# Two attention layers, each followed by a gated channel-mixing layer

A Trainium2 kernel in raw Bass, and a series of changes to it. Each change is traced through the code, then its result is given.

The kernel runs four batches of 512 tokens through two attention layers, `attention_a` and `attention_b`, each paired with a `Mixing` layer. `each_batch` pipelines the work, so the last trip, with `own` false, drains the attention of the final batch while the first three mixing batches run beside it, and `last_mixing` handles the fourth. The tensor engine writes products and transposes into the eight banks of `ps`, the scalar and vector engines evacuate them, and the Pool engine does part of the normalisation, the additions of the biases `boa` and `bob`, and the splitting of later weights. The scratch of `Mixing` reuses storage of other phases, such as the buffer that `split_later_weights` reads as `raw`. Within a block, order between queues, and between dependent instructions of one queue other than the tensor engine's, comes from counting semaphores, many of whose targets are computed by `nth` or from `k = self.f * B + b`.

## The inputs

The reference program's inputs, by name, type and shape:

~~~text
L0_attn_a_x: float32 [4, 512, 128]
L0_attn_a_Wq: float32 [128, 128]
L0_attn_a_bq: float32 [128]
L0_attn_a_Wk: float32 [128, 128]
L0_attn_a_bk: float32 [128]
L0_attn_a_Wv: float32 [128, 128]
L0_attn_a_bv: float32 [128]
L0_attn_a_Wo: float32 [128, 128]
L0_attn_a_bo: float32 [128]
L0_attn_b_Wqkv_w: float32 [3072, 128]
L0_attn_b_Wqkv_b: float32 [3072]
L0_attn_b_Wo_w: float32 [128, 1024]
L0_attn_b_Wo_b: float32 [128]
L0_attn_b_ghost: float32 [16]
L0_ffn_W_r: float32 [128, 128]
L0_ffn_W_k: float32 [128, 128]
L0_ffn_W_v: float32 [128, 128]
L0_ffn_mu_r: float32 [128]
L0_ffn_mu_k: float32 [128]
~~~

## The kernel

This version passes the check below. Parts that the changes do not touch are left out, as marked.

~~~python
from contextlib import ExitStack
import concourse.bass as bass
from concourse import mybir
F32 = mybir.dt.float32
F32R = mybir.dt.float32r
BF16 = mybir.dt.bfloat16
ALU = mybir.AluOpType
ACT = mybir.ActivationFunctionType
AX_X = mybir.AxisListType.X
P = 128
B = 4
S = 512
TILES = S // P
EPS = 1e-5
HEADS = 16
HD_A = P // HEADS
GROUP = 4
GROUPS = HEADS // GROUP
BLK = GROUP * HD_A
SCALE_A = HD_A ** -0.5
M_ROWS = 3 * BLK
HD_B = 64
PAIRS = HEADS // 2
SCALE_B = HD_B ** -0.5
CAUSAL = TILES * (TILES + 1) // 2 * P
ROW_AT = [P * i * (i + 1) // 2 for i in range(TILES + 1)]
COL_AT = [sum((TILES - k) * P for k in range(n)) for n in range(TILES + 1)]
UNITS = [(0,), (1,), (2, 3)]
# ... lines 29 to 31 left out
def each_batch(engine, batch):
    batch(0, False, True, True)
    with engine.Fori(1, B - 1) as b:
        batch(b, True, True, True)
    batch(B - 1, True, True, False)
    batch(B, True, False, False)
class Chip:
    def __init__(self, nc, ctx):
        self.nc, self.ctx = nc, ctx
    def sb(self, name, shape, dt=F32):
        return self.ctx.enter_context(self.nc.sbuf_tensor(name, shape, dt))
    def sems(self, *names):
        return [self.ctx.enter_context(self.nc.semaphore(n)) for n in names]
def memory(c):
    c.ps = c.ctx.enter_context(c.nc.psum_tensor("ps", [P, 8, 512], F32))
# ... lines 47 to 104 left out
def semaphores(c):
    c.first_loaded, c.ka_loaded, c.qa_loaded, c.va_loaded, c.x_loaded, c.boa_loaded, c.woa_loaded = c.sems(
        "first_loaded", "ka_loaded", "qa_loaded", "va_loaded", "x_loaded", "boa_loaded", "woa_loaded")
    c.wb_loaded, c.later_loaded, c.out_stored = c.sems("wb_loaded", "later_loaded", "out_stored")
    c.w_hi, c.w_lo, c.set_const, c.wb_scaled, c.wb_high, c.wb_low = c.sems(
        "w_hi", "w_lo", "set_const", "wb_scaled", "wb_high", "wb_low")
    c.ln_stats, c.ln_mean, c.ln_eps, c.ln_rstd, c.ln_xn, c.ln_turned = c.sems(
        "ln_stats", "ln_mean", "ln_eps", "ln_rstd", "ln_xn", "ln_turned")
# ... lines 113 to 182 left out
def later_loads(c, sp, d):
# ... lines 184 to 187 left out
    for dst, src in ((c.wr[:], d["wr"]), (c.wk[:], d["wk"]), (c.wv[:], d["wv"]), (c.mu[:], d["mu"]),
                     (c.ghost[:], d["ghost"].partition_broadcast(P)), (c.bob[:], d["bob"].partition_broadcast(P)),
                     (c.bvb[:], d["bvb"].partition_broadcast(P)),
                     (c.wob[:], d["wob"].rearrange("(h p) d -> p h d", p=P))):
        sp.dma_start(dst, src).then_inc(c.later_loaded, 16)
        n += 16
    sp.wait_ge(c.later_loaded, n)
def split_later_weights(c, pool):
    raw = c.v_b[:].rearrange("p t n -> p (t n)")
# ... lines 197 to 203 left out
    for n in range(3):
# ... lines 205 to 207 left out
        pool.tensor_tensor(c.wb_lo[:, w], raw[:, w], c.wb_hi[:, w].bitcast(F32), ALU.subtract)\
            .then_inc(c.wb_low, 1)
def ln_statistics(c, dve, l, b):
    k = l * B + b
# ... lines 212 to 234 left out
def ln_tensor(c, pe, l, b, bank):
    k = l * B + b
    for t in range(TILES):
        pe.wait_ge(c.ln_xn, nth(k, TILES, t + 1))
        mm = pe.transpose(c.ps[:, bank, t * P:(t + 1) * P], c.xn[:, t, :], c.ident[:])
    mm.then_inc(c.ln_turned, 1)
# ... lines 241 to 250 left out
class Mixing:
    def __init__(self, c, f):
# ... lines 253 to 259 left out
        self.dx, self.xr, self.xk, self.gated, self.relu_k, self.k_act, self.tanh_r = \
            [flat[:, n:n + S] for n in at]
    def norm_and_value(self, pe, b, prev=True, own=True):
        c, ps, k = self.c, self.c.ps, self.f * B + b
        if own:
            pe.wait_ge(c.r_tanh, k)
            ln_tensor(c, pe, self.l, b, 0)
        if prev:
            pe.wait_ge(c.kact_ok, k)
            for t in range(TILES):
                mm = pe.matmul(ps[:, 1, t * P:(t + 1) * P], self.k_act[:, t * P:(t + 1) * P], c.wv[:],
                               start=True, stop=True)
            mm.then_inc(c.v_ps, 1)
    def key_and_receptance(self, pe, b):
        c, ps, k = self.c, self.c.ps, self.f * B + b
        pe.wait_ge(c.gated_ok, k)
        pe.wait_ge(c.xk_ok, k + 1)
        pe.matmul(ps[:, 1, :], c.wk[:], self.xk, start=True, stop=True).then_inc(c.k_ps, 1)
        pe.wait_ge(c.xr_ok, k + 1)
        pe.wait_ge(c.xt_ok, k + 1)
        for t in range(TILES):
            mm = pe.matmul(ps[:, 0, t * P:(t + 1) * P], self.xr[:, t * P:(t + 1) * P], c.wr[:],
                           start=True, stop=True)
        mm.then_inc(c.r_ps, 1)
    def statistics(self, dve, b):
        if self.f == 0:
            dve.wait_ge(self.c.a_added, b + 1)
        else:
            dve.wait_ge(self.c.b_added, TILES * (b + 1))
        ln_statistics(self.c, dve, self.l, b)
# ... lines 290 to 319 left out
    def keep_input(self, act, b):
        c, ps, k = self.c, self.c.ps, self.f * B + b
        act.wait_ge(c.ln_turned, self.l * B + b + 1)
        act.wait_ge(c.xr_ok, k)
        act.activation(c.xt[:, 1:S + 1], ps[:, 0, :], ACT.Copy).then_inc(c.xt_ok, 1)
    def activations(self, act, b):
        c, ps, k = self.c, self.c.ps, self.f * B + b
        act.wait_ge(c.k_ps, k + 1)
        act.wait_ge(c.kact_ok, k)
        act.activation(self.relu_k, ps[:, 1, :], ACT.Relu).then_inc(c.k_relu, 1)
        act.wait_ge(c.k_relu, k + 1)
        act.wait_ge(c.v_ps, k)
        act.activation(self.k_act, self.relu_k, ACT.Square).then_inc(c.kact_ok, 1)
        act.wait_ge(c.r_ps, k + 1)
        act.wait_ge(c.gated_ok, k)
        act.activation(self.tanh_r, ps[:, 0, :], ACT.Tanh, scale=0.5).then_inc(c.r_tanh, 1)
    def pool(self, pool, b):
        ln_pool(self.c, pool, self.l, b)
# ... lines 338 to 342 left out
def last_mixing(c, f, out):
    mix, last = Mixing(c, f), B - 1
    with c.nc.Block() as block:
        @block.tensor
        def _(pe):
            mix.norm_and_value(pe, last)
            mix.key_and_receptance(pe, last)
            mix.norm_and_value(pe, B, own=False)
        @block.vector
        def _(dve):
            mix.statistics(dve, last)
            mix.vector(dve, last, more=False)
            mix.vector(dve, B, own=False, more=False)
        @block.scalar
        def _(act):
            mix.keep_input(act, last)
            mix.activations(act, last)
        @block.gpsimd
        def _(pool):
            mix.pool(pool, last)
        if out is not None:
            @block.sync
            def _(sp):
                mix.store(sp, out, (B - 2, B - 1))
                sp.wait_ge(c.out_stored, B * 16)
def attention_a(c, d):
    nc, ps = c.nc, c.ps
    MAXIMA = HEADS * TILES
    HALVES = HEADS * 2
    def k_stack(g, j):
        return c.stack[:, GROUP * (g % 2) + j, :]
    def q_stack(g):
        return c.q_stack[:, g % GROUPS, :]
    def probs(g, j):
        return c.probs[:, GROUP * (g % 2) + j, :]
    mix = Mixing(c, 0)
    VALUES_AT = (5, 8, 12, 15)
    MIX_AT = (6, 11)
    with nc.Block() as block:
        @block.tensor
        def _(pe):
# ... lines 384 to 386 left out
            def project_q(b, g):
                pe.wait_ge(c.ka_lo, nth(b, GROUPS, g + 1))
                three_passes(pe, ps[:, 7, :], (c.wqa_hi[:, g % GROUPS, :], c.wqa_lo[:, g % GROUPS, :]), (c.xn_hi[:], c.xn_lo[:]))\
                    .then_inc(c.qa_ps, 1)
            def project_values(b):
                pe.wait_ge(c.qa_lo, nth(b, GROUPS, 3))
                for t in range(TILES):
                    tok = slice(t * P, (t + 1) * P)
                    mm = three_passes(pe, ps[:, 7, tok], (c.xn_hi[:, tok], c.xn_lo[:, tok]),
                                      (c.wva_hi[:], c.wva_lo[:]))
                mm.then_inc(c.va_ps, 1)
# ... lines 398 to 446 left out
            def output_product(b):
                pe.wait_ge(c.at_sb, nth(b, 1, 0))
                for t in range(TILES):
                    mm = pe.matmul(ps[:, 7, t * P:(t + 1) * P], c.a_chan[:, t * P:(t + 1) * P], c.woa[:],
                                   start=True, stop=True)
                mm.then_inc(c.woa_ps, 1)
            def step(b, s, prev, own, more):
                if prev if s == 0 else own:
                    maxima_at = 2 if s == 3 else 1
                else:
                    maxima_at = None
                output_at = (6 if s == 3 else 4) if (own if s == 3 else prev) else None
                k_at, q_at = (9, 13) if s == 3 else (6, 11)
                following = own and (s < 3 or more)
                for i in range(16):
                    if own:
                        scores(b, s, i)
                    if own and prev and s == 3 and i == 0:
                        output_product(b)
                    if i == maxima_at:
                        if not own:
                            pe.wait_ge(c.oa_tok, nth(b, GROUPS, -3))
                        elif s == 2:
                            pe.wait_ge(c.va_ok, nth(b, 1, 1))
                        else:
                            pe.wait_ge(c.qa_lo, nth(b, GROUPS, s + 1))
                            if s == 3:
                                pe.wait_ge(c.a_added, nth(b, 1, 0))
                        turn_maxima(b, s - 1)
                    g, ti = divmod(16 * (s - 1) + i - 3, 16)
                    if own and g >= 0 or prev and g < 0:
                        scores_turned(b, g, ti)
                    if own and more and s == 3 and i == 4:
                        pe.wait_ge(c.m_set, nth(b, GROUPS, s))
                        ln_tensor(c, pe, 0, b + 1, 7)
                    if i == output_at:
                        if own and more and s == 3:
                            pe.wait_ge(c.xn_lo_ok, b + 2)
                        elif s == 0 or own:
                            pe.wait_ge(c.m_set, nth(b, GROUPS, s))
                        pe.wait_ge(c.oa_tok, nth(b, GROUPS, s - 3))
                        turn_output(b, s - 3)
                    if following and i == k_at:
                        pe.wait_ge(c.m_set, nth(b, GROUPS, s))
                        pe.wait_ge(c.qa_lo, nth(b, GROUPS, s + 1))
                        pe.wait_ge(c.oa_tok, nth(b, GROUPS, s - 2))
                        project_k(b, s + 1)
                    if following and i == q_at:
                        project_q(b, s + 1)
                    if (own if s >= 2 else prev) and i in VALUES_AT:
                        times_values(b, s - 2, VALUES_AT.index(i))
                    if own and s == 1 and i == 15:
                        project_values(b)
                    if not own and i == MIX_AT[0]:
                        mix.norm_and_value(pe, s, prev=s > 0)
                    if not own and i == MIX_AT[1]:
                        mix.key_and_receptance(pe, s)
                    if prev and s == 2 and i == 15:
                        if own:
                            pe.wait_ge(c.qa_lo, nth(b, GROUPS, 4))
                        turn_batch(b)
                if prev and not own and s == 2:
                    output_product(b)
            ln_tensor(c, pe, 0, 0, 7)
            pe.wait_ge(c.xn_lo_ok, 1)
            project_k(-1, 4)
            project_q(-1, 4)
            pe.wait_ge(c.woa_loaded, 16)
            def batch(b, prev, own, more):
                if not own:
                    pe.wait_ge(c.later_loaded, 8 * 16)
                for s in range(GROUPS if own else GROUPS - 1):
                    step(b, s, prev, own, more)
            each_batch(pe, batch)
        @block.vector
        def _(dve):
            def k_low(b, g):
                rows = slice(BLK, 2 * BLK)
                dve.wait_ge(c.ka_hi, nth(b, GROUPS, g + 1))
                dve.scalar_tensor_tensor(out=c.k_group[rows, :], in0=ps[rows, 7, :], scalar=c.bka[rows, g % GROUPS:g % GROUPS + 1],
                                         in1=c.k_group[rows, :].bitcast(F32), op0=ALU.add, op1=ALU.subtract)\
                   .then_inc(c.ka_lo, 1)
            def q_low(b, g):
                rows = slice(2 * BLK, 3 * BLK)
                dve.wait_ge(c.qa_hi, nth(b, GROUPS, g + 1))
                dve.scalar_tensor_tensor(out=q_stack(g)[rows, :], in0=ps[rows, 7, :],
                                         scalar=c.bqa[rows, g % GROUPS:g % GROUPS + 1], in1=q_stack(g)[rows, :].bitcast(F32),
                                         op0=ALU.add, op1=ALU.subtract).then_inc(c.qa_lo, 1)
            def mask_keys(b, g):
                dve.wait_ge(c.ka_lo, nth(b, GROUPS, g + 1))
                dve.wait_ge(c.t_ps, nth(b, HALVES, 8 * (g - 2) + 2))
                dve.tensor_scalar(k_stack(g, 0), c.k_group[:].bitcast(F32), c.head_mask[:, 0:1], None,
                                  ALU.mult).then_inc(c.km_dve, 1)
            def maximum(b, g, i):
                j, qt = divmod(i, TILES)
                n = 16 * g + i
                dve.wait_ge(c.n_ps, nth(b, MAXIMA, n + 1))
                if i == 0:
                    dve.wait_ge(c.m_lo, nth(b, GROUPS, g))
                dve.tensor_reduce(c.neg_max[:, j, qt:qt + 1], ps[:, n % 2, :], AX_X, ALU.max, negate=True)\
                   .then_inc(c.n_max, 1)
            def split_maxima(b, g):
                nm = c.neg_max[:].rearrange("p j t -> p t j")
                dve.wait_ge(c.n_max, nth(b, MAXIMA, 16 * g + 16))
                dve.wait_ge(c.m_turned, nth(b, GROUPS, g))
                dve.tensor_copy(c.max_cols[:, :, 0:GROUP, 0].bitcast(F32R), nm).then_inc(c.m_hi, 1)
                dve.wait_ge(c.m_hi, nth(b, GROUPS, g + 1))
                dve.tensor_tensor(c.max_cols[:, :, 0:GROUP, 1], nm, c.max_cols[:, :, 0:GROUP, 0],
                                  ALU.subtract).then_inc(c.m_lo, 1)
            def divide(b, g):
                at = BLK * (g % GROUPS)
                o = ps[:, 7, :].rearrange("p (t j d) -> p t j d", t=TILES, j=GROUP)
                dve.wait_ge(c.oa_turned, nth(b, GROUPS, g + 1))
                dve.reciprocal(c.inv_a[:], o[:, :, :, HD_A]).then_inc(c.oa_inv, 1)
                dve.wait_ge(c.oa_inv, nth(b, GROUPS, g + 1))
                if g == 0:
                    dve.wait_ge(c.at_turned, nth(b, 1, 0))
                dve.tensor_tensor(c.a_tok[:, :, at:at + BLK].rearrange("p t (j d) -> p t j d", j=GROUP),
                                  o[:, :, :, 0:HD_A],
                                  c.inv_a[:].rearrange("p t (j a) -> p t j a", a=1)
                                  .broadcast_to([P, TILES, GROUP, HD_A]), ALU.mult).then_inc(c.oa_tok, 1)
            def keep_values(b):
                dve.wait_ge(c.va_ps, nth(b, 1, 1))
                dve.wait_ge(c.oa_ps, nth(b, GROUPS, 0))
                dve.tensor_tensor(c.v_a[:, :, :, 0:HD_A],
                                  ps[:, 7, :].rearrange("p (t h d) -> p t h d", t=TILES, h=HEADS),
                                  c.bva[:].rearrange("p (a h d) -> p a h d", a=1, h=HEADS)
                                  .broadcast_to([P, TILES, HEADS, HD_A]), ALU.add).then_inc(c.va_ok, 1)
            def add_output(b):
                dve.wait_ge(c.woa_ps, nth(b, 1, 0))
                dve.wait_ge(c.x_bias, nth(b, 1, 0))
                x_b = c.x_res[:, bass.ds((b - 1) * TILES, TILES), :]
                dve.tensor_tensor(x_b, ps[:, 7, :].rearrange("p (t d) -> p t d", t=TILES), x_b, ALU.add)\
                   .then_inc(c.a_added, 1)
            def input_low(b):
                dve.wait_ge(c.xn_hi_ok, b + 1)
                dve.tensor_tensor(c.xn_lo[:], ps[:, 7, :], c.xn_hi[:].bitcast(F32), ALU.subtract)\
                   .then_inc(c.xn_lo_ok, 1)
            ln_statistics(c, dve, 0, 0)
            ln_normalise(c, dve, 0, 0)
            input_low(0)
            k_low(-1, 4)
            mask_keys(-1, 4)
            q_low(-1, 4)
            dve.wait_ge(c.x_loaded, (B - 1) * 16)
            def batch(b, prev, own, more):
                if not own:
                    dve.wait_ge(c.later_loaded, 8 * 16)
                    dve.wait_ge(c.wb_low, 3)
                    mix.statistics(dve, 0)
                    for s in range(3):
                        divide(b, s - 3)
                        mix.vector(dve, s, prev=s > 0, more=s < 2)
                    add_output(b)
                    return
                for s in range(GROUPS):
                    following = s < 3 or more
                    for i in range(16):
                        maximum(b, s, i)
                        if i == (7 if s == 3 else 5) and (prev or s == 3):
                            divide(b, s - 3)
                        if i == (11 if s == 3 else 8) and following:
                            k_low(b, s + 1)
                        if s < 3 and i == 14:
                            q_low(b, s + 1)
                            mask_keys(b, s + 1)
                        if prev and s == 3 and i == 0:
                            add_output(b)
                        if more and s == 2 and i == 13:
                            ln_statistics(c, dve, 0, b + 1)
                        if more and s == 3 and i == 1:
                            ln_normalise(c, dve, 0, b + 1)
                        if more and s == 3 and i == 5:
                            input_low(b + 1)
                    if more and s == 3:
                        q_low(b, s + 1)
                        mask_keys(b, s + 1)
                    split_maxima(b, s)
                    if s == 1:
                        keep_values(b)
            each_batch(dve, batch)
        @block.scalar
        def _(act):
            def k_high(b, g):
                act.wait_ge(c.ka_ps, nth(b, GROUPS, g + 1))
                act.wait_ge(c.km_dve, nth(b, GROUPS, g))
                act.wait_ge(c.km_act, nth(b, HEADS - GROUPS, (GROUP - 1) * g))
                act.activation(c.k_group[:], ps[:, 7, :], ACT.Identity,
                               bias=c.bka[:, g % GROUPS:g % GROUPS + 1])\
                   .then_inc(c.ka_hi, 1)
            def q_high(b, g):
                act.wait_ge(c.qa_ps, nth(b, GROUPS, g + 1))
                act.wait_ge(c.t_ps, nth(b, HALVES, 8 * (g - GROUPS) + 8))
                act.activation(q_stack(g), ps[:, 7, :], ACT.Identity,
                               bias=c.bqa[:, g % GROUPS:g % GROUPS + 1])\
                   .then_inc(c.qa_hi, 1)
            def mask_keys(b, g, j):
                act.wait_ge(c.ka_lo, nth(b, GROUPS, g + 1))
                act.wait_ge(c.t_ps, nth(b, HALVES, 8 * (g - 2) + 2 * j + 2))
                act.activation(k_stack(g, j), c.k_group[:].bitcast(F32), ACT.Copy, scale=c.head_mask[:, j:j + 1])\
                   .then_inc(c.km_act, 1)
            def set_maxima(b, g):
                act.wait_ge(c.m_turned, nth(b, GROUPS, g + 1))
                act.activation(c.q_stack[M_ROWS:P, g % GROUPS, :], ps[0:BLK, 7, :], ACT.Copy).then_inc(c.m_set, 1)
            def exponentials(b, g, n):
                half = 8 * g + n
                act.wait_ge(c.t_ps, nth(b, HALVES, half + 1))
                if n == 0:
                    act.wait_ge(c.oa_ps, nth(b, GROUPS, g - 1))
                at = 2 + 2 * (half % 2)
                col = 2 * (n % 2) * S
                act.activation(probs(g, n // 2)[:, col:col + 2 * S].rearrange("p (k n) -> p k n", k=2),
                               ps[:, at:at + 2, :], ACT.Exp, scale=SCALE_A).then_inc(c.t_exp, 1)
            def keep_output(b, g):
                act.wait_ge(c.oa_ps, nth(b, GROUPS, g + 1))
                act.wait_ge(c.oa_turned, nth(b, GROUPS, g))
                act.activation(c.o_sb[:], ps[:, 6, :], ACT.Copy).then_inc(c.oa_sb, 1)
            def keep_turned(b):
                act.wait_ge(c.at_turned, nth(b, 1, 0))
                act.activation(c.a_chan[:], ps[:, 7, :], ACT.Copy).then_inc(c.at_sb, 1)
            def input_high(b):
                act.wait_ge(c.ln_turned, b + 1)
                act.wait_ge(c.qa_ps, nth(b, GROUPS, 0))
                act.wait_ge(c.va_ps, nth(b, 1, 0))
                act.activation(c.xn_hi[:], ps[:, 7, :], ACT.Copy).then_inc(c.xn_hi_ok, 1)
            input_high(0)
            k_high(-1, 4)
            q_high(-1, 4)
            mask_keys(-1, 4, 1)
            def batch(b, prev, own, more):
                if not own:
                    act.wait_ge(c.wb_low, 3)
                for s in range(GROUPS if own else GROUPS - 1):
                    following = own and (s < 3 or more)
                    before = own if s >= 2 else prev
                    last = own if s >= 1 else prev
                    if before:
                        exponentials(b, s - 2, 6)
                    if last:
                        set_maxima(b, s - 1)
                    if before:
                        exponentials(b, s - 2, 7)
                    for n in range(6):
                        if own and n < 2:
                            mask_keys(b, s, n + 2)
                        if last:
                            exponentials(b, s - 1, n)
                        if not own and n == 1:
                            mix.keep_input(act, s)
                        if not own and n == 4:
                            mix.activations(act, s)
                        if following and s == 3 and n == 0:
                            input_high(b + 1)
                        if following and n == (3 if s == 3 else 1):
                            k_high(b, s + 1)
                        if following and n == (5 if s == 3 else 3):
                            q_high(b, s + 1)
                    if prev and s == 2:
                        keep_turned(b)
                    if following:
                        mask_keys(b, s + 1, 1)
                    if before:
                        keep_output(b, s - 2)
            each_batch(act, batch)
        @block.sync
        def _(sp):
            later_loads(c, sp, d)
        @block.gpsimd
        def _(pool):
            ln_pool(c, pool, 0, 0)
            pool.wait_ge(c.boa_loaded, 16)
            add_bias(c, pool, 0, 0, c.boa)
            split_later_weights(c, pool)
            def batch(b, prev, own, more):
                if not own:
                    for s in range(3):
                        mix.pool(pool, s)
                if more:
                    ln_pool(c, pool, 0, b + 1)
                    add_bias(c, pool, 0, b + 1, c.boa)
            each_batch(pool, batch)
def attention_b(c, out):
    nc, ps = c.nc, c.ps
    SCORES = PAIRS * TILES
    mix = Mixing(c, 1)
    flat = c.probs[:].rearrange("p s n -> p (s n)")
    def part(p, which):
        return c.stack[:, 4 * (p % 2) + which, :]
# ... lines 735 to 743 left out
    def unit_columns(u):
        return COL_AT[UNITS[u][0]], sum(TILES - k for k in UNITS[u]) * P
    def unit_bank(a, u):
        return 4 + (3 * a + u) % 2
    VALUE_STEPS = (0, 1, 3, 4)
    def values_before_step(p):
        return 2 * sum(1 for v in VALUE_STEPS if v < p)
    def values_for(p):
        return 0 if p < 0 else TILES if p < PAIRS // 2 else 2 * TILES
    def value_tile(n):
        return n % TILES, n // TILES
    with nc.Block() as block:
        @block.tensor
        def _(pe):
            def project(p, which, bank, done):
                col = which * HEADS * HD_B + (p % PAIRS) * P
                three_passes(pe, ps[:, bank, :], (c.wb_hi[:, col:col + P], c.wb_lo[:, col:col + P]),
                             (c.xn_hi[:], c.xn_lo[:])).then_inc(done, 1)
# ... lines 762 to 819 left out
            def project_values(b, p, n):
                t, half = value_tile(n)
                tok = slice(t * P, (t + 1) * P)
                col = 2 * HEADS * HD_B + half * S
                pe.wait_ge(c.xp_dve, nth(b, 2 * HEADS, 4 * (p - 1) + 3 + n % 2))
                three_passes(pe, ps[:, 4 + n % 2, :], (c.xn_hi[:, tok], c.xn_lo[:, tok]),
                             (c.wb_hi[:, col:col + S], c.wb_lo[:, col:col + S])).then_inc(c.vb_ps, 1)
            def output_product(b, t, own):
                if t == 0:
                    pe.wait_ge(c.ob_sb, nth(b, PAIRS, 0))
                if t < 2:
                    pe.wait_ge(c.xp_dve, nth(b, 2 * HEADS, 7 + t if own else 0))
                else:
                    pe.wait_ge(c.b_added, nth(b, TILES, t - 5))
                for p in range(PAIRS):
                    mm = pe.matmul(ps[:, 4 + t % 2, 0:P], out_at(p)[:, t * P:(t + 1) * P],
                                   c.wob[:, p, :], start=(p == 0), stop=(p == PAIRS - 1))
                mm.then_inc(c.wob_ps, 1)
            def step(b, p, prev, own, more):
                turns = own if p >= 1 else prev
                values = own if p >= 2 else prev
                following = own and p + 1 < PAIRS
                ahead = more and p + 1 == PAIRS
                if own:
                    scores(b, p, 0)
                if following or ahead:
                    pe.wait_ge(c.inv_sb, nth(b, PAIRS, p - 2))
                    pe.wait_ge(c.kb_lo, nth(b, PAIRS, p + 1))
                if following:
                    project(p + 1, 0, 7, c.qb_ps)
                if ahead:
                    ln_tensor(c, pe, 2, b + 1, 7)
                if turns:
                    turn(b, p - 1, 0, 0)
                    turn(b, p - 1, 0, 1)
                if own:
                    scores(b, p, 1)
                if values:
                    times_values(b, p - 2, 0)
                if turns:
                    turn(b, p - 1, 0, 2)
                if following:
                    pe.wait_ge(c.qb_lo, nth(b, PAIRS, p + 2))
                    project(p + 1, 1, 7, c.kb_ps)
                if ahead:
                    pe.wait_ge(c.xn_lo_ok, B + b + 2)
                    project(p + 1, 0, 7, c.qb_ps)
                if not own and p > 0:
                    mix.key_and_receptance(pe, p - 1)
                if own:
                    scores(b, p, 2)
                if turns:
                    turn(b, p - 1, 1, 0)
                    turn(b, p - 1, 1, 1)
                if values:
                    times_values(b, p - 2, 1)
                if ahead:
                    pe.wait_ge(c.qb_lo, nth(b, PAIRS, p + 2))
                    project(p + 1, 1, 7, c.kb_ps)
                if own:
                    scores(b, p, 3)
                if values and not ahead:
                    if own:
                        pe.wait_ge(c.kb_lo, nth(b, PAIRS, min(p + 2, PAIRS)))
                    turn_reciprocals(b, p - 2)
                if turns:
                    turn(b, p - 1, 1, 2)
                if values:
                    times_values(b, p - 2, 2)
                    times_values(b, p - 2, 3)
                if ahead:
                    pe.wait_ge(c.kb_lo, nth(b, PAIRS, p + 2))
                    turn_reciprocals(b, p - 2)
                if own and p in VALUE_STEPS:
                    for n in (0, 1):
                        project_values(b, p, values_before_step(p) + n)
                if not own:
                    mix.norm_and_value(pe, p, prev=p > 0)
                if prev and p == 2:
                    for t in range(TILES):
                        output_product(b, t, own)
                if not own and p == 2:
                    mix.key_and_receptance(pe, p)
            ln_tensor(c, pe, 2, 0, 7)
            pe.wait_ge(c.xn_lo_ok, B + 1)
            project(PAIRS, 0, 7, c.qb_ps)
            pe.wait_ge(c.qb_lo, 1)
            project(PAIRS, 1, 7, c.kb_ps)
            def batch(b, prev, own, more):
                for p in range(PAIRS if own else 3):
                    step(b, p, prev, own, more)
            each_batch(pe, batch)
        @block.vector
        def _(dve):
            def low(b, p, which, hi_ready, done):
                dve.wait_ge(hi_ready, nth(b, PAIRS, p + 1))
                dve.scalar_tensor_tensor(out=part(p, 2 * which + 1), in0=ps[:, 7, :],
                                         scalar=c.bqkb[:, which, p % PAIRS:p % PAIRS + 1], in1=part(p, 2 * which).bitcast(F32),
                                         op0=ALU.add, op1=ALU.subtract).then_inc(done, 1)
            def maxima(b, p, i):
                n = TILES * p + i
                at = 2 * (i % 2)
                dve.wait_ge(c.s_ps, nth(b, SCORES, n + 1))
                if i == 0:
                    dve.wait_ge(c.s_exp, nth(b, 2 * SCORES, 8 * (p - 7)))
                dve.tensor_reduce(c.neg_max_b[:, 2 * p:2 * p + 2, i], ps[:, at:at + 2, 0:(i + 1) * P], AX_X,
                                  ALU.max, negate=True).then_inc(c.s_max, 1)
            def copy_turned(b, p, a, u):
                col, w = unit_columns(u)
                dve.wait_ge(c.xp_ps, nth(b, 3 * HEADS, 6 * p + 3 * a + u + 1))
                dve.wait_ge(c.ob_ps, nth(b, PAIRS, p - 1))
                dve.tensor_copy(pt_at(p, a)[:, col:col + w], ps[:, unit_bank(a, u), 0:w]).then_inc(c.xp_dve, 1)
            def reciprocals(b, p):
                heads = slice((2 * p) % HEADS, (2 * p) % HEADS + 2)
                dve.wait_ge(c.s_exp, nth(b, 2 * SCORES, 8 * p + 8))
                dve.wait_ge(c.wide_ok, nth(b, PAIRS, p))
                dve.tensor_tensor(c.den_b[:], c.sum_b[:, heads, :],
                                  c.ghost[:, heads].rearrange("p (a b) -> p a b", b=1)
                                  .broadcast_to([P, 2, TILES]), ALU.add).then_inc(c.den_ok, 1)
                dve.wait_ge(c.den_ok, nth(b, PAIRS, p + 1))
                dve.reciprocal(c.inv_b[:], c.den_b[:]).then_inc(c.inv_ok, 1)
            def finish(b, p):
                dve.wait_ge(c.ob_ps, nth(b, PAIRS, p + 1))
                dve.wait_ge(c.inv_sb, nth(b, PAIRS, p + 1))
# ... lines 944 to 961 left out
            def step(b, p, prev, own, more):
                turns = own if p >= 1 else prev
                following = own and p + 1 < PAIRS
                ahead = more and p + 1 == PAIRS
                if own:
                    maxima(b, p, 0)
                if own if p >= 3 else prev:
                    finish(b, p - 3)
                if following:
                    low(b, p + 1, 0, c.qb_hi, c.qb_lo)
                if turns:
                    copy_turned(b, p - 1, 0, 1)
                if ahead:
                    input_low(b + 1)
                if own:
                    maxima(b, p, 1)
                if turns:
                    copy_turned(b, p - 1, 0, 2)
                    reciprocals(b, p - 1)
                if more and p + 2 == PAIRS:
                    ln_statistics(c, dve, 2, b + 1)
                if own:
                    maxima(b, p, 2)
                if following:
                    low(b, p + 1, 1, c.kb_hi, c.kb_lo)
                if ahead:
                    low(b, p + 1, 0, c.qb_hi, c.qb_lo)
                if turns:
                    copy_turned(b, p - 1, 1, 1)
                if ahead:
                    low(b, p + 1, 1, c.kb_hi, c.kb_lo)
                if own:
                    maxima(b, p, 3)
                if turns:
                    copy_turned(b, p - 1, 1, 2)
                if more and p + 2 == PAIRS:
                    ln_normalise(c, dve, 2, b + 1)
                if own and p in VALUE_STEPS:
                    for n in (0, 1):
                        keep_values(b, values_before_step(p) + n)
                if not own:
                    mix.vector(dve, p, prev=p > 0, more=p < 2)
                if prev and p == 2:
                    for t in range(TILES):
                        add_output(b, t)
# ... lines 1007 to 1011 left out
            def batch(b, prev, own, more):
                if not own:
                    mix.statistics(dve, 0)
                for p in range(PAIRS if own else 3):
                    step(b, p, prev, own, more)
            each_batch(dve, batch)
        @block.scalar
        def _(act):
            def high(b, p, which, ps_ready, done):
                act.wait_ge(ps_ready, nth(b, PAIRS, p + 1))
                act.wait_ge(c.s_ps, nth(b, SCORES, TILES * (p - 1)))
                act.activation(part(p, 2 * which), ps[:, 7, :], ACT.Identity, bias=c.bqkb[:, which, p % PAIRS:p % PAIRS + 1])\
                   .then_inc(done, 1)
            def exponentials(b, p, i):
                w = (i + 1) * P
                act.wait_ge(c.s_max, nth(b, SCORES, TILES * p + i + 1))
                if i == 0:
                    act.wait_ge(c.xp_ps, nth(b, 3 * HEADS, 6 * (p - 1)))
                    act.wait_ge(c.den_ok, nth(b, PAIRS, p - 4))
                for a in range(2):
                    h = 2 * p + a
                    act.activation(p_at(p, a)[:, ROW_AT[i]:ROW_AT[i] + w], ps[:, 2 * (i % 2) + a, 0:w], ACT.Exp,
                                   bias=c.neg_max_b[:, h, i:i + 1], accum_out=c.sum_b[:, h, i:i + 1])\
                       .then_inc(c.s_exp, 1)
            def copy_turned(b, p, a):
                act.wait_ge(c.xp_ps, nth(b, 3 * HEADS, 6 * p + 3 * a + 1))
                act.wait_ge(c.ob_ps, nth(b, PAIRS, p - 1))
                act.activation(pt_at(p, a)[:, 0:S], ps[:, unit_bank(a, 0), :], ACT.Copy).then_inc(c.xp_act, 1)
            def reciprocal_rows(b, p):
                act.wait_ge(c.inv_turned, nth(b, PAIRS, p + 1))
                act.wait_ge(c.ob_sb, nth(b, PAIRS, p))
                act.activation(c.inv_chan[:], ps[:, 7, :], ACT.Copy).then_inc(c.inv_sb, 1)
            def input_high(b):
                act.wait_ge(c.ln_turned, 2 * B + b + 1)
                act.wait_ge(c.vb_ps, nth(b, 2 * TILES, 0))
                act.wait_ge(c.kb_ps, nth(b, PAIRS, 0))
                act.activation(c.xn_hi[:], ps[:, 7, :], ACT.Copy).then_inc(c.xn_hi_ok, 1)
            def step(b, p, prev, own, more):
                turns = own if p >= 1 else prev
                values = own if p >= 2 else prev
                following = own and p + 1 < PAIRS
                ahead = more and p + 1 == PAIRS
                if own:
                    exponentials(b, p, 0)
                if following:
                    high(b, p + 1, 0, c.qb_ps, c.qb_hi)
                if ahead:
                    input_high(b + 1)
                if turns:
                    copy_turned(b, p - 1, 0)
                if not own and p > 0:
                    mix.activations(act, p - 1)
                if own:
                    exponentials(b, p, 1)
                if following:
                    high(b, p + 1, 1, c.kb_ps, c.kb_hi)
                if ahead:
                    high(b, p + 1, 0, c.qb_ps, c.qb_hi)
                if turns:
                    copy_turned(b, p - 1, 1)
                if own:
                    exponentials(b, p, 2)
                if values and not ahead:
                    reciprocal_rows(b, p - 2)
                if ahead:
                    high(b, p + 1, 1, c.kb_ps, c.kb_hi)
                if own:
                    exponentials(b, p, 3)
                if ahead:
                    reciprocal_rows(b, p - 2)
                if not own:
                    mix.keep_input(act, p)
                if not own and p == 2:
                    mix.activations(act, p)
            input_high(0)
            high(-1, PAIRS, 0, c.qb_ps, c.qb_hi)
            high(-1, PAIRS, 1, c.kb_ps, c.kb_hi)
            def batch(b, prev, own, more):
                for p in range(PAIRS if own else 3):
                    step(b, p, prev, own, more)
            each_batch(act, batch)
        @block.sync
        def _(sp):
            mix.store(sp, out, (0, 1))
        @block.gpsimd
        def _(pool):
            def widen(b, p):
                pool.wait_ge(c.inv_ok, nth(b, PAIRS, p + 1))
                pool.wait_ge(c.inv_turned, nth(b, PAIRS, p))
                pool.tensor_tensor(c.inv_wide[:], c.inv_b[:].rearrange("p a (t d) -> p t a d", d=1)
                                   .broadcast_to([P, TILES, 2, HD_B]),
                                   c.zero[:].rearrange("p (a b d) -> p a b d", a=1, b=1)
                                   .broadcast_to([P, TILES, 2, HD_B]), ALU.add).then_inc(c.wide_ok, 1)
            ln_pool(c, pool, 2, 0)
            add_bias(c, pool, 2, 0, c.bob)
            def batch(b, prev, own, more):
                if prev:
                    widen(b, -1)
                if not own:
                    for p in range(3):
                        mix.pool(pool, p)
                if own:
                    for p in range(PAIRS - 1):
                        if more and p == PAIRS - 3:
                            ln_pool(c, pool, 2, b + 1)
                        widen(b, p)
                if more:
                    add_bias(c, pool, 2, b + 1, c.bob)
            each_batch(pool, batch)
def build(nc, d, out):
    with ExitStack() as ctx:
        c = Chip(nc, ctx)
        memory(c)
        semaphores(c)
# ... lines 1126 to 1130 left out
def kernel(**inputs):
# ... lines 1132 to 1162 left out
    d = {k: nc.dram_tensor("in_" + k, v.shape, mybir.dt.from_np(v.dtype), kind="ExternalInput").ap()
         for k, v in arrays.items()}
    out = nc.dram_tensor("out", (B, S, P), F32, kind="ExternalOutput").ap()
# ... lines 1166 to 1169 left out
~~~

## The check

Each version is built for the chip and then run in the instruction-level simulator with its race detector on. The run must end, and the outputs must be finite and agree with the reference within bounds. A version can fail by a data race (a PSUM bank conflict among them), a semaphore race, a deadlock, NaN or inf, wrong values, a read of memory that it has not written, or a refusal by the build. The simulator fills memory that was never written with NaN and refuses most reads of bytes that still belong to an earlier tile.

## Change 1, to the kernel above

~~~diff
--- before.py
+++ after.py
@@ -591,8 +591,6 @@
             dve.wait_ge(c.x_loaded, (B - 1) * 16)
             def batch(b, prev, own, more):
                 if not own:
-                    dve.wait_ge(c.later_loaded, 8 * 16)
-                    dve.wait_ge(c.wb_low, 3)
                     mix.statistics(dve, 0)
                     for s in range(3):
                         divide(b, s - 3)
~~~

The change removes the vector engine's waits on `later_loaded` and `wb_low` from the branch of `attention_a` that handles the batch with `own` false. Two things are to be checked: whether the vector engine's first read of `c.mu` in `mix.vector` is ordered after `later_loads` by other waits, and whether its first writes to the `Mixing` scratch come after `split_later_weights` has finished reading `raw`.

`later_loads` issues eight DMAs that each add 16 to `later_loaded`, so 128 means that all eight have landed. The tensor engine still runs `pe.wait_ge(c.later_loaded, 8 * 16)` before step 0 of this batch, and at `i == output_at`, which is 4, it issues `turn_output(b, s - 3)`. The vector engine calls `divide(b, s - 3)` ahead of `mix.vector`. With b = 4 and g = -3, `dve.wait_ge(c.oa_turned, nth(b, GROUPS, g + 1))` asks for 14, which that turn supplies. The read of `c.mu` stands behind the loads.

Each of three passes of `split_later_weights` ends with a subtraction that reads `raw` and adds 1 to `wb_low`. The scalar engine keeps `act.wait_ge(c.wb_low, 3)` ahead of `set_maxima(b, s - 1)`, which makes the sixteenth increment of `m_set`. Before `turn_output` the tensor engine runs `pe.wait_ge(c.m_set, nth(b, GROUPS, s))`, a wait for 16. The `oa_turned` wait in `divide` therefore also puts the scratch writes after the last read of `raw`.

Verdict: it passes the check.

Result: the version passed the check.

## Change 2, to the kernel above

~~~diff
--- before.py
+++ after.py
@@ -513,8 +513,6 @@
             project_q(-1, 4)
             pe.wait_ge(c.woa_loaded, 16)
             def batch(b, prev, own, more):
-                if not own:
-                    pe.wait_ge(c.later_loaded, 8 * 16)
                 for s in range(GROUPS if own else GROUPS - 1):
                     step(b, s, prev, own, more)
             each_batch(pe, batch)
~~~

The change removes the tensor engine's wait on `later_loaded` before the steps of the `attention_a` batch with `own` false. Two things are to be checked: whether the reads of `c.wk` and `c.wr` in `key_and_receptance` are ordered after `later_loads` through `xk_ok` and `xr_ok`, and whether the read of `c.wv` in `norm_and_value` is ordered after it through `kact_ok`.

In the batch with `own` false, the vector engine runs `dve.wait_ge(c.later_loaded, 8 * 16)` before `mix.statistics(dve, 0)` and every `mix.vector`. Eight DMAs adding 16 each make 128, so all of them have landed by then. `key_and_receptance` first runs at s = 0, i = 11, with k = 0. It reads `c.wk` after `pe.wait_ge(c.xk_ok, k + 1)` and `c.wr` after `pe.wait_ge(c.xr_ok, k + 1)`. Both counts must reach 1, and `mix.vector` supplies `xk` and `xr` from behind the load wait. Both reads are ordered.

`norm_and_value` reads `c.wv` only under `if prev:`, and the call passes `prev=s > 0`, so the first such read is at s = 1 with k = 1. It waits for `kact_ok` at 1. The scalar engine's Square adds that increment after `k_relu` reaches 1, the Relu follows `k_ps` at 1, and `k_ps` comes from the `c.wk` product behind `xk_ok`. The chain leads back to the same vector wait, so `c.wv` has landed too.

Verdict: it passes the check.

Result: the version passed the check.

## Change 3, to the kernel above

~~~diff
--- before.py
+++ after.py
@@ -1081,7 +1081,6 @@
                     reciprocal_rows(b, p - 2)
                 if not own:
                     mix.keep_input(act, p)
-                if not own and p == 2:
                     mix.activations(act, p)
             input_high(0)
             high(-1, PAIRS, 0, c.qb_ps, c.qb_hi)
~~~

The change drops the test `if not own and p == 2:` in the scalar engine's `step` of `attention_b`, leaving `mix.activations(act, p)` under the `if not own:` of `mix.keep_input`. Two things are to be checked: whether the wait on `k_ps` can be met given where `key_and_receptance` is issued, and whether each mixing batch reaches `activations` once, with the earlier `mix.activations(act, p - 1)` call still present.

`activations` for batch 0 now closes the scalar engine's step 0 and waits for `k_ps` at 5, since `self.f` is 1 and k = 4. The tensor engine issues `mix.key_and_receptance(pe, p - 1)` for it in step 1, after `times_values(b, p - 2, 0)`. What that path takes from the scalar engine, the two `copy_turned` calls, `reciprocal_rows` and `keep_input`, lies ahead of the call in step 0. The wait can be met.

The line `mix.activations(act, p - 1)` still opens step 1, so batch 0 is activated twice in succession. The first call's Square reads `self.relu_k` and takes `kact_ok` from 4 to 5. The second call has the same k, and `act.wait_ge(c.kact_ok, k)` is content with 4. Its Relu writes `self.relu_k` while nothing has waited for the Square that reads it, which is a data race.

The second Square also brings `kact_ok` to 6, so `norm_and_value` for p = 2 can pass on batch 0's `k_act`. That fault comes later, in the tensor engine's step 2.

Verdict: it fails with a data race.

Result: the version failed with a data race.

~~~text
RaceCondition: Single-core race (core 0)
WRITE(probs) without proper synchronization with prior op READ(probs) which is Activation instruction #693, but this WRITE is only synchronized with Activation instructions through #692.
Prior Instruction I-8599 : ACT Activation wait:S[v_ps]>=4 out=[dt.float32@probs_set+14848:[[16384, 128], [1, 512]]] in=[dt.float32@probs_set+14336:[[16384, 128], [1, 512]], 0, 1, 0] func=ActivationFunctionType.Square  update:S[kact_ok]++1
Current Instruction I-8605 : ACT Activation wait:S[kact_ok]>=4 out=[dt.float32@probs_set+14336:[[16384, 128], [1, 512]]] in=[dt.float32@ps_set+512:[[4096, 128], [1, 512]], 0, 1, 0] func=ActivationFunctionType.Relu  update:S[k_relu]++1
~~~

## Change 4, to the kernel above

~~~diff
--- before.py
+++ after.py
@@ -674,8 +674,6 @@
             q_high(-1, 4)
             mask_keys(-1, 4, 1)
             def batch(b, prev, own, more):
-                if not own:
-                    act.wait_ge(c.wb_low, 3)
                 for s in range(GROUPS if own else GROUPS - 1):
                     following = own and (s < 3 or more)
                     before = own if s >= 2 else prev
~~~

The change removes the scalar engine's wait on `wb_low` before the steps of the `attention_a` batch with `own` false. Two things are to be checked: whether the write of `c.xt` in `keep_input` is ordered after the vector engine's `wb_low` wait through `ln_xn` and `ln_turned`, and whether the writes of `relu_k`, `k_act` and `tanh_r` in `activations` are ordered after it through `k_ps`.

Each of three passes of `split_later_weights` ends with a subtraction that reads `raw` and adds 1 to `wb_low`. The vector engine keeps `dve.wait_ge(c.wb_low, 3)` ahead of `mix.statistics(dve, 0)`. `keep_input` writes `c.xt` after `act.wait_ge(c.ln_turned, self.l * B + b + 1)`. The matching increment is on the last transpose of `ln_tensor`, each of whose four transposes waits on `ln_xn` for rows normalised from those statistics. The write of `c.xt` is behind the vector engine's wait.

In `activations` for batch 0, k = 0. The Relu writes `self.relu_k` after `k_ps` reaches 1, and that product reads `self.xk` after `pe.wait_ge(c.xk_ok, k + 1)`. `mix.vector` supplies `xk` from behind the `wb_low` wait. The Square writes `self.k_act` after `k_relu` reaches 1, so it follows the Relu. The Tanh writes `self.tanh_r` after `r_ps` reaches 1, whose products follow `xr_ok` at 1, again from `mix.vector`. All three scratch writes come after the third subtraction on `raw`.

Verdict: it passes the check.

Result: the version passed the check.

## Change 5, on top of change 2

~~~diff
--- before.py
+++ after.py
@@ -589,8 +589,6 @@
             dve.wait_ge(c.x_loaded, (B - 1) * 16)
             def batch(b, prev, own, more):
                 if not own:
-                    dve.wait_ge(c.later_loaded, 8 * 16)
-                    dve.wait_ge(c.wb_low, 3)
                     mix.statistics(dve, 0)
                     for s in range(3):
                         divide(b, s - 3)
~~~

The change removes the vector engine's waits on `later_loaded` and `wb_low` in the `attention_a` batch with `own` false, where the tensor engine no longer waits on `later_loaded`. Two things are to be checked: whether a remaining wait orders reads of `c.mu`, `c.wk`, `c.wr` and `c.wv` after their loads, and whether the vector engine's `Mixing` scratch writes follow the reads of `raw` in `split_later_weights`.

The tensor queue has no `later_loaded` wait in the version it starts from, and the vector queue now loses its own. Before `mix.vector`, the vector engine waits on `a_added`, which its own `add_output` raises, and in `divide` on `oa_turned` at 14. The tensor engine reaches that turn after `m_set` at 16, from a scalar queue that waited on `wb_low`. `wb_low` counts three Pool subtractions over `raw` and `wb_hi`, not the arrival of a load. The eight DMAs signal `later_loaded`, and `sp.wait_ge(c.later_loaded, n)` holds only the sync queue. The vector engine's read of `c.mu` is therefore unordered with its load: a data race. `c.wk` and `c.wr` follow behind `xk_ok` and `xr_ok`, and `c.wv` behind `kact_ok`, so `c.mu` is met first.

For `raw`, `act.wait_ge(c.wb_low, 3)` remains ahead of the sixteenth `m_set` increment, in `set_maxima(b, s - 1)`. The links from `m_set` to `oa_turned` carry it to `divide`, so the scratch writes do follow the reads of `raw`. That order says nothing about `c.mu`.

Verdict: it fails with a data race.

Result: the version failed with a data race.

~~~text
RaceCondition: Single-core race (core 0)
READ(mu) without proper synchronization with prior op WRITE(mu) that updates later_loaded to 64, but this READ only waited on later_loaded >= 0. The prior op is SDMA packets on HWDGE queue of SP (qSPDynamicHW) engines 0,1,2,3,4,5,6,7,8,9,10,11,12,13,14,15 (#13 on engine 0).
Prior Instruction I-3375 :  SP DMACopy out=[dt.float32@mu_set:[[2, 128], [1, 2]]] in=[dt.float32@in_mu_set:[[2, 128], [1, 2]]] queue=qSPDynamicHW mode=Copy oob_is_err=True cce_op=AluOpType.bypass single_packet=False ant_dge_precooked=True  update:S[later_loaded]+=16
[cut]
~~~
